# A change to a kernel

A Trainium2 kernel in Tile. Each change is traced through the code before it is run; then its result is given, and at the end why.

## The inputs

The reference program's inputs, by name, type and shape:

~~~text
x: float32 [8192, 32]
src: int32 [262144]
dst: int32 [262144]
edge_attr_32: float32 [262144, 32]
edge_attr_4: float32 [262144, 4]
edge_type_64: int32 [262144]
edge_weight: float32 [262144]
L0_gnn_weight: float32 [64, 32, 32]
L3_gnn_W1: float32 [32, 64]
L3_gnn_b1: float32 [64]
L3_gnn_W2: float32 [64, 256]
L3_gnn_b2: float32 [256]
L3_gnn_si_w0: float32 [8, 8]
L3_gnn_si_w1: float32 [8, 8]
~~~

## The kernel

This version passes the check below. Parts that the changes do not touch are left out, as marked.

~~~python
from contextlib import ExitStack
import numpy as np
import concourse.bacc as bacc
import concourse.bass as bass
import concourse.tile as tile
from concourse import mybir
from concourse._compat import with_exitstack
from concourse.bass_utils import run_bass_kernel_spmd
from concourse.masks import make_identity
FP = mybir.dt.float32
BF = mybir.dt.bfloat16
I32 = mybir.dt.int32
AF = mybir.ActivationFunctionType
OP = mybir.AluOpType
AX = mybir.AxisListType
PSUM = bass.MemoryType.PSUM
DRAM = bass.MemoryType.DRAM
P = 128
N = 8192
E = 262144
D = 32
R = 64
NB = N // P
# ... lines 24 to 27 left out
TT = E // P
GT = 8
GG = TT // GT
WS = N // GG
WT = 32
LC = 8
NC = E // P
TG = 4
# ... lines 36 to 44 left out
BC = 16
CH = 64
CC = 512
NCC = P * D // CC
def ready(c):
    return min(GG, 4 * (LC * (c + 1) - 1) + 5)
# ... lines 51 to 53 left out
def plan():
# ... lines 55 to 62 left out
    for g in range(GG):
# ... lines 64 to 66 left out
        while due >= 1:
            if job is None:
# ... lines 69 to 82 left out
    if job is not None:
        out[-1][4] = True
    return out
class Flow:
# ... lines 87 to 89 left out
    def after(self, *marks):
        for sem, n in filter(None, marks):
            if self.seen.get(id(sem), 0) < n:
                self.e.wait_ge(sem, n)
                self.seen[id(sem)] = n
        return self.e
    def mark(self, ins):
        ins.then_inc(self.sem, 1)
        self.n += 1
        self.seen_self = self.n
        return (self.sem, self.n)
# ... lines 101 to 107 left out
    def mark(self):
        return (self.sem, self.n)
MS = 64
# ... lines 111 to 116 left out
WIN = 48
# ... lines 118 to 121 left out
def in_order(ctx: ExitStack, tc, x, a, w0, w1, b1, w2, si, keep):
# ... lines 123 to 136 left out
    for name, dt in (("src", I32), ("row", I32), ("rel", FP)):
# ... lines 138 to 140 left out
    sb("iota_s", [P, P])
# ... lines 142 to 145 left out
    sb("small", [P, 8])
    sb("lnf", [P, 3, LC * D])
    sb("lns", [P, 4, LC])
    sb("arena", [P, AW])
    m["bank"] = pool.tile([P, 8, 512], FP, name="bank")
    res = keep.tile([P, NB, D], FP, name="x_a")
    m["x_a"] = res
# ... lines 153 to 156 left out
def raw_layers(tc, x, a, w0, w1, b1, w2, si, m, bad):
    nc = tc.nc
    PE, V, A, G, S = (Flow(tc, e, n) for e, n in ((nc.tensor, "pe"), (nc.vector, "dve"), (nc.scalar, "act"),
                                                  (nc.gpsimd, "pool"), (nc.sync, "sp")))
    bank, arena = m["bank"], m["arena"]
    x_a, x_b, src, row, rel = (m[k] for k in ("x_a", "x_b", "src", "row", "rel"))
    ident, shift, stack, small = (m[k] for k in ("ident", "shift", "stack", "small"))
    iota_s = m["iota_s"]
    ytab, xtab, hist, cmat = (m[k] for k in ("ytab", "xtab", "hist", "cmat"))
    amat = [m["amat0"], m["amat1"]]
    class Carve:
        def __init__(self, at=0):
            self.at = at
        def __call__(self, *shape, dt=FP, parts=P):
            n = int(np.prod(shape))
            words = n // {BF: 2, U8: 4}.get(dt, 1)
# ... lines 173 to 188 left out
    def own(f, ins):
        mk = f.mark(ins)
        f.after(mk)
        return mk
# ... lines 193 to 207 left out
    oh = cut(4, GT // 2, P, 2, dt=BF)
    xp = cut(4, GT, 3, D, dt=BF)
    win = cut(WIN, D)
# ... lines 211 to 216 left out
    nxt = cut(TT, dt=I32)
# ... lines 218 to 236 left out
    iota = bank[:, 7, 0:P]
# ... lines 238 to 240 left out
    dsti = rel.bitcast(I32)
# ... lines 242 to 246 left out
    nxt_in = load(A, "ld_nxt", nxt, a["nxt"])
# ... lines 248 to 252 left out
    g2 = G.mark(G.e.iota(base, pattern=[[WS, GG], [0, GT]], base=-WS, channel_multiplier=0))
    g0 = G.mark(G.e.iota(iota_s, pattern=[[1, P]], base=0, channel_multiplier=0,
# ... lines 255 to 263 left out
    own(G, G.e.affine_select(out=mask, in_=mask, compare_op=OP.is_ge, fill=0.0, base=0,
                             pattern=[[0, 16], [-8, 16]], channel_multiplier=1))
    g4 = G.mark(G.e.affine_select(out=mask, in_=mask, compare_op=OP.is_ge, fill=0.0, base=7,
                                  pattern=[[0, 16], [8, 16]], channel_multiplier=-1))
    nm = G.mark(G.e.iota(node, pattern=[[1, 64]], base=0, channel_multiplier=64,
                         allow_small_or_imprecise_dtypes=True))
    eps, ok = small[:, 0:1], small[:, 2:6]
    V.e.memset(eps, EPS)
    V.e.memset(small[:, 1:2], 1.0)
    V.after(g0)
    V.e.tensor_copy(m["iota_b"], iota_s[:, 0:16])
    pair = m["pair"]
    own(V, V.e.tensor_copy(pair, iota_s[:, :, None].to_broadcast([P, P, 2])))
    V.e.tensor_copy(iota, pair.rearrange("p c r -> p (c r)").bitcast(FP))
# ... lines 278 to 281 left out
    own(V, V.e.memset(small[:, 6:8], 0.0))
    begun = {}
    def beginnings():
        bf, xi = base.rearrange("p g t -> p (g t)"), x_a.rearrange("p d f -> p (d f)").bitcast(I32)
        V.after(dst_in, g2)
        own(V, V.e.tensor_tensor(bf, dsti, bf, op=OP.subtract))
        own(V, V.e.tensor_scalar(xi, bf, 15, None, op0=OP.bitwise_and))
        own(V, V.e.tensor_copy(lo_b.rearrange("p (n t g) -> p n t g", t=GT, g=16),
                               xi.rearrange("p (n g t) -> p n t g", t=GT, g=16)))
        own(V, V.e.tensor_scalar(xi, bf, 4, None, op0=OP.arith_shift_right))
# ... lines 292 to 294 left out
        own(V, V.e.tensor_tensor(nxt, dsti, nxt, op=OP.is_gt))
        V.e.tensor_reduce(ok[:, 2:3], nxt, AX.X, OP.max)
        own(V, V.e.tensor_copy(rel, bf))
# ... lines 298 to 313 left out
        for k in range(8):
# ... lines 315 to 323 left out
            cm = own(V, V.e.tensor_reduce(c16[:, 2 * k:2 * k + 2, :], ev, AX.X, OP.add))
            yield
        S.after(cm)
        hm = h_ld.add(S.e.dma_start(hist[2:GG + 2].rearrange("(s g) h c -> (g h) s c", s=16), c16))
        yield
        S.after(hm)
# ... lines 330 to 350 left out
        own(V, V.e.tensor_copy(small[:, 7:8], bank[:, 6, 0:1]))
        own(V, V.e.tensor_scalar(idx, pre[:, 1 - f, :], small[:, 7:8], None, op0=OP.add))
# ... lines 353 to 366 left out
        own(V, V.e.tensor_reduce(ok[:, 3:4], pre[:, f, :], AX.X, OP.max))
        V.e.tensor_reduce(ok[:, 0:1], rel, AX.X, OP.max)
        own(V, V.e.tensor_reduce(ok[:, 1:2], rel, AX.X, OP.min))
# ... lines 370 to 372 left out
        om = V.mark(V.e.tensor_scalar(ok[:, 3:4], ok[:, 3:4], float(MS), ok[:, 2:3], op0=OP.is_gt, op1=OP.max))
# ... lines 374 to 376 left out
        PE.after(om)
        pm = PE.mark(PE.e.matmul(bank[0:1, 6, 8:9], ok[:, 3:4], small[:, 1:2], start=True, stop=True))
# ... lines 379 to 389 left out
    for j in range(NB // 4):
        for c in range(4):
            if busy:
                busy = next(rest, 0) is None
            u = (4 * j + c) % NY
            ld = y_ld[u]
            for h in range(2):
# ... lines 397 to 406 left out
                freed[b] = Q.mark(Q.e.tensor_copy(o, yp) if Q is V else Q.e.activation(o, yp, AF.Copy))
# ... lines 408 to 410 left out
    x_in = load(S, "ld_x", x_a, x.rearrange("(d p) f -> p d f", p=P))
# ... lines 412 to 437 left out
    def normalize(l, c, acc, pm, x_in, x_out, x3=None, more=None):
        ds = slice(c * LC, (c + 1) * LC)
        y, yc, sq = (lnf[:, k].rearrange("p (d f) -> p d f", f=D) for k in range(3))
        V.after(pm, ln_last[0])
        read = own(V, V.e.tensor_add(y, acc.rearrange("p (d f) -> p d f", f=D), x_in[:, ds, :]))
        if more is not None:
            own(V, V.e.tensor_add(y, y, more[:, ds, :]))
        own(V, V.e.tensor_reduce(lns[:, 0], y, AX.X, OP.add))
        own(V, V.e.tensor_scalar(lns[:, 1], lns[:, 0], 1.0 / D, None, op0=OP.mult))
        vm = V.mark(V.e.tensor_sub(yc, y, lns[:, 1, :, None].to_broadcast([P, LC, D])))
        A.after(vm)
        V.after(A.mark(A.e.activation(sq, yc, AF.Square)))
        A.after(V.mark(V.e.tensor_reduce(lns[:, 2], sq, AX.X, OP.add)))
        V.after(A.mark(A.e.activation(lns[:, 0], lns[:, 2], AF.Sqrt, bias=eps, scale=1.0 / D)))
        own(V, V.e.reciprocal(lns[:, 3], lns[:, 0]))
        xo = x_out[:, ds, :]
        ln_last[0] = V.mark(V.e.tensor_tensor(xo, yc, lns[:, 3, :, None].to_broadcast([P, LC, D]), op=OP.mult))
        if x3 is not None:
            r1, r2 = y, sq
            V.after(ln_last[0])
            own(V, V.e.tensor_copy(x3[:, ds, 0:D], xo))
            own(V, V.e.tensor_sub(r1, xo, x3[:, ds, 0:D]))
            own(V, V.e.tensor_copy(x3[:, ds, D:2 * D], r1))
            own(V, V.e.tensor_sub(r2, r1, x3[:, ds, D:2 * D]))
            ln_last[0] = V.mark(V.e.tensor_copy(x3[:, ds, 2 * D:], r2))
        if l == 2:
            S.after(ln_last[0])
            x_st.add(S.e.dma_start(xtab.rearrange("(d p) f -> p d f", p=P)[:, ds, :], xo))
        return read
    def windows(c, acc, free):
        d0 = c * LC
        todo = []
        for j in [0, 1, 2, 3, -2, -1, 4]:
            lo, hi = 0, LC
# ... lines 472 to 477 left out
        nw = win.shape[1] // 4
        wv = win.rearrange("p (d j) f -> p d j f", j=4)
# ... lines 480 to 487 left out
        for n, (j, lo, hi, g0) in enumerate(pieces):
            ins = PE.e.matmul(acc[:, lo * D:hi * D].rearrange("p (d f) -> p d f", f=D),
# ... lines 490 to 497 left out
    def one_hot(o, t, n):
        return V.e.tensor_tensor(o, iota[:, None, :].to_broadcast([P, n, P]),
                                 rel[:, t:t + n, None].to_broadcast([P, n, P]), op=OP.is_equal)
# ... lines 501 to 507 left out
        V.e.tensor_scalar(holdi, srci, 7, None, op0=OP.arith_shift_right)
        own(V, V.e.tensor_tensor(key, key, node[:, :, None].to_broadcast([P, 64, MS]), op=OP.subtract))
        own(V, V.e.tensor_scalar(key, key, 0.0, 1000.0, op0=OP.not_equal, op1=OP.mult))
        own(V, V.e.tensor_scalar(srci, srci, 127, None, op0=OP.bitwise_and))
# ... lines 512 to 536 left out
    def matrices(i):
# ... lines 538 to 550 left out
        for q in range(4):
# ... lines 552 to 555 left out
            for j in range(4):
                for h in range(2):
                    hs_ = slice(64 * h, 64 * h + 64)
# ... lines 559 to 589 left out
    def load1(n, *more):
        c, z = items[n]
        k, before = slot_of(n)
        S.after(stored[8 * c + 6], stored[8 * c + 7], used1.get(before), *more)
        land1[n] = m_ld[k].add(S.e.dma_start(slot1[k], amat[c // 16][c % 16, z, 0:P * 2048].rearrange("(p w) -> p w", w=2048)))
    def pump():
        while loaded[0] < n_in + 5:
# ... lines 597 to 599 left out
            if made < 8 * (c + 1) or (before is not None and before >= 0 and before not in used1):
# ... lines 601 to 604 left out
    def products(n, acc, first, last):
# ... lines 606 to 609 left out
        for s in range(8):
            q = s % 4
            ins = PE.e.matmul(acc[q * D:(q + 1) * D, :].rearrange("p (u h j) -> p u h j", h=2, j=4),
                              x_b[:, 8 * z + s, :], mv[:, s], start=(first and s < 4), stop=(last and s >= 4),
# ... lines 614 to 616 left out
    def take(dest, acc, pm, *free):
        A.after(pm, *free)
        return A.mark(A.e.activation(dest.rearrange("p (u j h) -> p u h j", h=2, j=4),
                                     acc.rearrange("p (u h j) -> p u h j", h=2, j=4), AF.Copy))
# ... lines 621 to 643 left out
    def layer1(g):
        ended = []
        while order1 and order1[0][0] == g:
            _, c, z, first, last, h = order1.pop(0)
            n = n_in - len(order1) - 1
            PE.after(acc_free[0])
            pm = products(n, bank[:, 6, 256 * h:256 * (h + 1)], first, last)
            pump()
            if last:
# ... lines 653 to 668 left out
    def widen(c, ks=range(4)):
# ... lines 670 to 673 left out
        for k in ks:
            o = ring[k].rearrange("p (u r) -> p u r", r=64)
            ms = []
            for e, F in enumerate((V, A)):
                us = slice(SHARE[e], SHARE[e + 1])
                F.after(land[32 + c], ring_free[k])
                src_, dst_ = v[:, us, 64 * k:64 * (k + 1)], o[:, us, :]
                ms.append(F.mark(F.e.activation(dst_, src_, AF.Copy) if F is A else F.e.tensor_copy(dst_, src_)))
            cast[c].append(ms)
    def early_counts(g):
# ... lines 684 to 689 left out
        elif 4 <= k < 12:
            q, u = (k - 4) // 4, slice((k - 4) % 4 * 32, (k - 4) % 4 * 32 + 32)
# ... lines 692 to 698 left out
    NO = 4
    oh_free = [None] * NO
    agg_free = [freed[0], freed[0]]
    G.after(r0, *y_done)
    V.after(*y_done)
    own(V, V.e.tensor_copy(rel_b, rel))
# ... lines 705 to 707 left out
    done = 0
    per = 4
    AHEAD = 12
# ... lines 711 to 714 left out
    def fetch_rows(g, h, let):
        if g < GG:
            G.after(let)
            gathers(ytab, row, g * GT // WT, g * GT % WT + h * GT // 2, GT // 2)
            if h == 1:
                landed[g] = under_way[-1]
# ... lines 721 to 728 left out
        own(V, V.e.tensor_scalar(pi, xv.bitcast(I32), upper16, None, op0=OP.bitwise_and))
        V.e.tensor_copy(part[0], tf(x_ps))
        taken[k][g % 4] = own(V, V.e.tensor_tensor(r, xv, x_ps, op=OP.subtract))
        own(V, V.e.tensor_scalar(pi, r.bitcast(I32), upper16, None, op0=OP.bitwise_and))
# ... lines 733 to 735 left out
    def bank_out(n):
        V.after(sums_of[per * n + per - 1])
        agg_free[n % 2] = vm = V.mark(V.e.tensor_reduce(
            win[:, per * n % WIN:per * n % WIN + per, :], bank[:, n % 2, 0:per * 3 * D].rearrange("p (g c f) -> p g f c", c=3, f=D),
            AX.X, OP.add))
        return vm
    prev_parts = [None]
    for g in range(AHEAD):
        for h in range(2):
            fetch_rows(g, h, None)
    for g in range(GG + 2):
        if g >= 2 and (g - 2) % per == per - 1:
            vm = bank_out((g - 2) // per)
            while done < NB // LC and ready(done) <= g - 1:
                acc = bank[:, (g - 2) // per % 2, 0:LC * D]
                agg_free[(g - 2) // per % 2] = vm = normalize(0, done, acc, windows(done, acc, (vm,)), x_a, x_b)
                normed[done] = ln_last[0]
                done += 1
        if g >= GG:
            continue
        h, bk, c = g % NO, (g // per) % 2, g % per
# ... lines 757 to 759 left out
        pairs(oh[:, h], P, rel_b[:, g * GT:(g + 1) * GT])
        PE.after(parts(g))
        if c == 0:
            PE.after(agg_free[bk])
        for t in range(GT):
            ins = PE.e.matmul(bank[:, bk, 3 * c * D:3 * (c + 1) * D], oh[:, h, t // 2, :, t % 2],
# ... lines 766 to 768 left out
        fetch_rows(g + AHEAD, 0, sums_of[g])
# ... lines 770 to 775 left out
        fetch_rows(g + AHEAD, 1, now(PE))
        layer1(g)
        if made == CB and soon[0] is None:
            soon[0] = g
        if soon[0] is not None:
# ... lines 781 to 813 left out
    zf = [None, None]
    own_part = [None]
    zx_in = {}
    def self_part(j):
# ... lines 818 to 822 left out
        PE.after(normed2[j // 2], zf[u], own_part[0])
# ... lines 824 to 826 left out
    def self_rest(j):
        xv = x_b[:, 4 * j:4 * j + 4, :].rearrange("p d f -> p (d f)")
        u = j % 2
        PE.after(zx_in[j], zf[1 - u])
        V.after(PE.mark(PE.e.matmul(bank[:, 6, 0:P], zx[:, u], sis, start=True, stop=True)))
        zf[u] = V.mark(V.e.tensor_add(z[:, 4 * j:4 * j + 4, :].rearrange("p d f -> p (d f)"), bank[:, 6, 0:P], xv))
    def turn(l, c, n, am):
        nb = 2 if l == 1 else 4
        o = outs[0] % 2
        d0 = c * nb % LC
# ... lines 837 to 841 left out
        if d0 + nb == LC:
            out_free[o] = normalize(l, c * nb // LC, bank[:, 2 + o, 0:LC * D], pm, x_b if l == 1 else x_a,
                                    x_a if l == 1 else x_b, x3 if l == 1 else None,
                                    y1 if l == 1 else None)
            outs[0] += 1
            if l == 2:
                normed2[c * nb // LC] = ln_last[0]
# ... lines 849 to 859 left out
        if pend:
            turn(*pend)
        pend = (1, c, c, am)
        if c == 0:
            widen(0, [2])
    bring(1, pm)
    turn(*pend)
    ring_free[3] = pm
    widen(0, [3])
    PE.after(ln_last[0])
    lag = []
    self_todo, self_open = [], []
    for c in range(16):
        n = 32 + c
        b = n % 2
        if len(lag) > 1:
            c0 = lag[0][1]
            turn(*lag.pop(0))
            if c0 % 2 == 1:
                self_todo += [c0 - 1, c0]
        for j in self_open:
            self_rest(j)
        self_open = [j for j in self_todo if j < c - 3][:2]
        for j in self_open:
            self_todo.remove(j)
            self_part(j)
        PE.after(sum_bank[b])
        for k in range(4):
            PE.after(*cast[c][k])
            mv = ring[k].rearrange("p (u s j) -> p s u j", s=16, j=4)
            for s4 in range(4):
                for e in range(3):
                    for q in range(4):
                        s = 4 * s4 + q
                        ins = PE.e.matmul(bank[q * D:(q + 1) * D, b, 0:512].rearrange("p (u j) -> p u j", j=4),
                                          x3[:, 16 * k + s, e * D:(e + 1) * D], mv[:, s],
                                          start=(k == 0 and s4 == 0 and e == 0), stop=(k == 3 and s4 == 3 and e == 2),
                                          tile_position=(0, q * D))
            ring_free[k] = pm = PE.mark(ins)
        bring(c + 2)
        widen(c + 1)
        A.after(pm, sum_free[b])
        sum_bank[b] = am = A.mark(A.e.activation(
            sums[:, b, 0:512].rearrange("p (u j h) -> p u h j", h=2, j=4),
            bank[:, b, 0:512].rearrange("p (u h j) -> p u h j", h=2, j=4), AF.Copy))
        lag.append((2, c, n, am))
    for x in lag:
        turn(*x)
        if x[1] % 2 == 1:
            self_todo += [x[1] - 1, x[1]]
    free = [now(PE), now(V), now(A), now(G)]
    for j in self_open:
        self_rest(j)
    for j in self_todo:
        self_part(j)
        self_rest(j)
    cut = Carve()
    xg = cut(4, WT, D)
    win = cut(GG, D)
    taken[:] = [[None] * (WT // TP) for _ in range(4)]
    G.after(*free)
    w1_s = cut(64)
    b1_s = cut(1)
    w2_s = cut(256)
    b2_s = cut(256)
    hs = cut(2, 512)
    ef = cut(3, 2, 512)
    sh = cut(3, WT, 4)
    a0 = cut(2, WT, 16)
    vs = cut(8, 8, 3)
    a1 = cut(8, 8)
    vm = cut(2, WT, 3, 8)
    MW = 344
    NP, NO = 6, 6
    LAG3 = 4
    p = cut(NP, 4, MW)
    pr = cut(2, 4, 64)
    red = cut(2, 4, 8)
    oh = cut(NO, 4, P)
    r1 = cut(24)
# ... lines 940 to 946 stand in the diff
    for h in range(2):
        c_ld.add(S.e.dma_start(b1_s[64 * h:64 * h + 64], b1))
        c_ld.add(S.e.dma_start(w2_s[64 * h:64 * h + 64], w2[0:64, :]))
    c_in = c_ld.add(S.e.dma_start(b2_s, w2[64:65, :].to_broadcast([P, 256])))
    e_ld = [Landing(tc, f"ld_ef{k}") for k in range(3)]
    s_ld = [Landing(tc, f"ld_sh{k}") for k in range(3)]
    ef_free, sh_free = [None] * 3, [None] * 3
    NQ = TT // 4
    G.after(x_st.mark())
    batch = {}
    def fetch(s):
        k = s % 3
        S.after(ef_free[k], sh_free[k])
        e_in = e_ld[k].add(S.e.dma_start(ef[:, k], a["ea32"][:, 2 * s:2 * s + 2, :]))
        s_in = s_ld[k].add(S.e.dma_start(sh[:, k].rearrange("p t c -> p (t c)"),
                                         a["ea4"][:, 4 * s * WT:4 * (s + 1) * WT]))
        batch[s] = dict(e=e_in, s=s_in)
    AHEAD = 8
    rows = {}
    factor = {}
    def fetch_rows(q):
        if q < NQ:
            G.after(quad.get(q - AHEAD, {}).get("w"))
            rows[q // 2] = gathers(xtab, src, q // 8, q % 8 * 4, 4)
    def factors(r):
        k, landed = rows[r]
        s, ts = r // 4, slice(r % 4 * 8, r % 4 * 8 + 8)
        b = batch[s]
        b["xg"] = k
        u = s % 2
        if r % 4 == 0:
            shb = sh[:, s % 3]
            V.after(b["s"])
            V.after(V.mark(V.e.tensor_scalar(shb, shb, ALPHA, None, op0=OP.mult)))
        shv = sh[:, s % 3, ts]
        V.after(landed[-1], factor.get(r - 1))
        xv = xg[:, k, ts]
        v = xv[:, :, 8:].rearrange("p t (i m) -> p t i m", m=3)
        vmk = V.mark(V.e.tensor_tensor(vs, v, shv[:, :, None, 1:4].to_broadcast([P, 8, 8, 3]), op=OP.mult))
        V.e.tensor_tensor(a0[:, u, ts, 0:8], xv[:, :, 0:8], shv[:, :, 0:1].to_broadcast([P, 8, 8]), op=OP.mult)
        V.e.tensor_tensor(vm[:, u, ts].rearrange("p t m i -> p t i m"), v,
                          shv[:, :, None, 0:1].to_broadcast([P, 8, 8, 3]), op=OP.mult)
        V.after(vmk)
        rm = V.mark(V.e.tensor_reduce(a1, vs, AX.X, OP.add))
        V.after(rm)
        factor[r] = V.mark(V.e.tensor_scalar(a0[:, u, ts, 8:16], a1, float(C110), None, op0=OP.mult))
    fetch(0)
    fetch(1)
    fetch(2)
    PE.after(*free)
# ... lines 997 to 1026 stand in the diff
        return PE.e.matmul(bank[:, b, c0:512].rearrange("p (r c) -> p r c", c=256), ident,
                           b2_s[:, None, :].to_broadcast([P, 2 - c0 // 256, 256]), start=(c0 == 0), stop=True,
                           skip_group_check=True)
    def biases(k, wp):
        A.after(w_free[k])
        return A.mark(A.e.activation(wp, b2_s[:, None, :].to_broadcast([P, 4, 256]), AF.Copy))
    for q in range(AHEAD):
        fetch_rows(q)
# ... lines 1035 to 1064 stand in the diff
        if q % 2 == 0 and q + 2 < NQ:
            factors(q // 2 + 1)
        V.after(prev)
        if q < NQ:
            V.after(factor[q // 2])
        V.after(quad.get(q - NP, {}).get("a"))
        ins = None
        if 0 <= q - 2 < NQ:
            c = q - 2
            ins = V.e.tensor_tensor(p[:, c % NP, :, 320:344].rearrange("p t (o m) -> p t o m", m=3),
                                    red[:, c % 2, :, :, None].to_broadcast([P, 4, 8, 3]),
                                    sh[:, (c // 8) % 3, (c % 8) * 4:(c % 8) * 4 + 4, None, 1:4].to_broadcast([P, 4, 8, 3]),
                                    op=OP.mult)
        if 0 <= q - 1 < NQ:
            ins = V.e.tensor_reduce(red[:, (q - 1) % 2], pr[:, (q - 1) % 2].rearrange("p t (o i) -> p t o i", i=8),
                                    AX.X, OP.add)
        if q < NQ:
            k, wp = quad[q]["k"]
# ... lines 1083 to 1089 stand in the diff
                              xg[:, batch[s]["xg"], qs, None, 0:8].to_broadcast([P, 4, 8, 8]), op=OP.mult)
            V.e.tensor_tensor(pq[:, :, 0:128].rearrange("p t (o k) -> p t o k", k=16),
                              wp[:, :, 0:128].rearrange("p t (o k) -> p t o k", k=16),
                              a0[:, u, qs, None, :].to_broadcast([P, 4, 8, 16]), op=OP.mult)
            for mm in range(3):
                ins = V.e.tensor_tensor(pq[:, :, 128 + 64 * mm:192 + 64 * mm].rearrange("p t (o i) -> p t o i", i=8),
                                        wp[:, :, 192:256].rearrange("p t (o i) -> p t o i", i=8),
                                  vm[:, u, qs, mm, None, :].to_broadcast([P, 4, 8, 8]), op=OP.mult)
        if ins is not None:
            d = V.mark(ins)
            if q < NQ + 2:
                quad.setdefault(q, {})["v"] = d
            if q < NQ:
                w_free[k] = d
                if 4 * (q + 1) % TP == 0:
                    taken[batch[s]["xg"]][4 * (q % 8) // TP] = d
            if 0 <= q - 2 < NQ and (q - 2) % 8 == 7:
                s = (q - 2) // 8
                sh_free[s % 3] = d
                if s + 3 < NS:
                    fetch(s + 3)
# ... lines 1111 to 1129 stand in the diff
    nc = tc.nc
    V, A, G, T = nc.vector, nc.scalar, nc.gpsimd, nc.tensor
    dram = ctx.enter_context(tc.tile_pool(name="dram", bufs=1, space=DRAM))
    const = ctx.enter_context(tc.tile_pool(name="const", bufs=1))
    recs = dram.tile([NSLOT, W], FP, name="recs")
    ytab = dram.tile([N * R, D], FP, name="ytab")
    xtabs = [dram.tile([N, D], FP, name=f"xtab{i}") for i in range(3)]
    parts = [dram.tile([NG, P, D], FP, name=f"parts{i}") for i in range(4)]
    ident = const.tile([P, P], FP, name="ident")
    make_identity(nc, ident)
    iota_n = const.tile([P, P], FP, name="iota_n")
    G.iota(iota_n, pattern=[[1, P]], base=0, channel_multiplier=0, allow_small_or_imprecise_dtypes=True)
    iota_p = const.tile([P, 1], FP, name="iota_p")
    G.iota(iota_p, pattern=[[0, 1]], base=0, channel_multiplier=1, allow_small_or_imprecise_dtypes=True)
    eps = const.tile([P, 1], FP, name="eps")
    V.memset(eps, EPS)
    ones_f = const.tile([P, P], FP, name="ones_f")
    V.memset(ones_f, 1.0)
    gsel = const.tile([P, 5, NB], FP, name="gsel")
    with ExitStack() as ph:
        big = ph.enter_context(tc.tile_pool(name="big", bufs=1))
        wk = ph.enter_context(tc.tile_pool(name="wk", bufs=2))
        rp = ph.enter_context(tc.tile_pool(name="rp", bufs=3))
        ps = ph.enter_context(tc.tile_pool(name="ps", bufs=1, space=PSUM))
        dst_i = big.tile([P, NC], I32, name="dst_i")
        nc.sync.dma_start(dst_i, dst.rearrange("(p c) -> p c", p=P))
        src_i = big.tile([P, NC], I32, name="src_i")
        A.dma_start(src_i, src.rearrange("(p c) -> p c", p=P))
        et_i = big.tile([P, NC], I32, name="et_i")
        A.dma_start(et_i, et.rearrange("(p c) -> p c", p=P))
        ew_s = big.tile([P, NC], FP, name="ew_s")
        nc.sync.dma_start(ew_s, ew.rearrange("(p c) -> p c", p=P))
        bk_i = big.tile([P, NC], I32, name="bk_i")
        V.tensor_scalar(bk_i, dst_i, 7, None, op0=OP.arith_shift_right)
        bk = big.tile([P, NC], BF, name="bk")
        V.tensor_copy(bk, bk_i)
        lo_i = big.tile([P, NC], I32, name="lo_i")
        V.tensor_scalar(lo_i, dst_i, 127, None, op0=OP.bitwise_and)
        cnt = big.tile([P, NB], FP, name="cnt")
        for b in range(NB):
            eq = wk.tile([P, NC], BF, name="eq")
            V.tensor_scalar(eq, bk, float(b), None, op0=OP.is_equal, op1=OP.add, accum_out=cnt[:, b:b + 1])
        upper = big.tile([P, P], FP, name="upper")
        V.tensor_scalar(upper, iota_n, iota_p, None, op0=OP.is_gt)
        upper_b = big.tile([P, P], BF, name="upper_b")
        V.tensor_copy(upper_b, upper)
        ones_b = big.tile([P, P], BF, name="ones_b")
        V.memset(ones_b, 1.0)
        def groups_of(shape, n, name):
            i = big.tile(shape, I32, name=name + "_i")
            V.tensor_scalar(i, n, float(GE - 1), None, op0=OP.add)
            j = big.tile(shape, I32, name=name + "_j")
            V.tensor_scalar(j, i, GE.bit_length() - 1, None, op0=OP.arith_shift_right)
            f = big.tile(shape, FP, name=name)
            V.tensor_copy(f, j)
            return f
        nb_ps = ps.tile([NB, P], FP, name="pa")
        T.matmul(nb_ps, cnt, ones_f, start=True, stop=True)
        pg = groups_of([NB, P], nb_ps, "pg")
        gs_ps = ps.tile([P, NB], FP, name="pa")
        T.matmul(gs_ps, pg, upper[:NB, :NB], start=True, stop=True)
        gstart = big.tile([P, NB], FP, name="gstart")
        V.tensor_copy(gstart, gs_ps)
        ge_ps = ps.tile([P, NB], FP, name="pa")
        T.matmul(ge_ps, pg, ident[:NB, :NB], start=True, stop=True)
        gend = big.tile([P, NB], FP, name="gend")
        V.tensor_add(gend, gstart, ge_ps)
        gid = big.tile([P, 5], FP, name="gid")
        G.iota(gid, pattern=[[P, 5]], base=0, channel_multiplier=1, allow_small_or_imprecise_dtypes=True)
        for c in range(5):
            lt = big.tile([P, NB], FP, name="lt")
            V.tensor_scalar(lt, gend, gid[:, c:c + 1], None, op0=OP.is_gt)
            V.scalar_tensor_tensor(gsel[:, c, :], gstart, gid[:, c:c + 1], lt, op0=OP.is_le, op1=OP.mult)
        nn_ps = ps.tile([P, 1], FP, name="pa")
        cnt2 = big.tile([P, NB, 2], FP, name="cnt2")
        V.tensor_copy(cnt2, cnt[:, :, None].to_broadcast([P, NB, 2]))
        T.matmul(nn_ps, cnt2.rearrange("p b h -> p (b h)"), ones_f[:, :1], start=True, stop=True)
        pn = big.tile([P, 2], FP, name="pn")
        V.tensor_copy(pn[:, 1:2], nn_ps)
        pgc = groups_of([P, 1], pn[:, 1:2], "pgc")
        V.tensor_copy(pn[:, 0:1], pgc)
        half = big.tile([P, NB, 2], FP, name="half")
        G.iota(half, pattern=[[2, NB], [0, 2]], base=0, channel_multiplier=0, allow_small_or_imprecise_dtypes=True)
        par_i = big.tile([P, 1], I32, name="par_i")
        G.iota(par_i, pattern=[[0, 1]], base=0, channel_multiplier=1)
        par_j = big.tile([P, 1], I32, name="par_j")
        V.tensor_scalar(par_j, par_i, 1, None, op0=OP.bitwise_and)
# ... lines 1217 to 1236 left out
        V.tensor_scalar(s_(4), s_(3), float(GE), s_(2), op0=OP.mult, op1=OP.add)
# ... lines 1238 to 1241 left out
        G.iota(jv, pattern=[[1, half_ge]], base=0, channel_multiplier=0, allow_small_or_imprecise_dtypes=True)
        V.tensor_scalar(s_(7), par, float(half_ge), None, op0=OP.mult)
        jw = big.tile([P, half_ge], FP, name="jw")
        V.tensor_scalar(jw, jv, s_(7), None, op0=OP.add)
        used = big.tile([P, half_ge], FP, name="used")
        V.tensor_scalar(used, jw, s_(1), s_(6), op0=OP.is_lt, op1=OP.mult)
        ppos = big.tile([P, half_ge], I32, name="ppos")
        V.scalar_tensor_tensor(ppos, jw, s_(5), used, op0=OP.add, op1=OP.add)
# ... lines 1250 to 1258 left out
        G.iota(iota_b, pattern=[[1, NB], [0, BC]], base=0, channel_multiplier=0, allow_small_or_imprecise_dtypes=True)
        before = big.tile([P, BC, BC], BF, name="before")
# ... lines 1261 to 1271 left out
            yp = ps.tile([P, R * D], FP, name="py")
# ... lines 1273 to 1278 left out
        V.tensor_scalar(run, gstart, float(GE), None, op0=OP.mult)
        ea32_v = ea32.rearrange("(p c) d -> p c d", p=P)
        ea4_v = ea4.rearrange("(p c) d -> p c d", p=P)
        for ch in range(NC // CH):
            cs = slice(ch * CH, (ch + 1) * CH)
# ... lines 1284 to 1303 left out
            V.tensor_reduce(pos, pw, AX.X, OP.add)
            sel = wk.tile([P, nk, BC], FP, name="sel")
            for k in range(nk):
                oh = wk.tile([P, NB, BC], BF, name="oh")
                V.tensor_tensor(oh, iota_b, bkc[:, k, None, :].to_broadcast([P, NB, BC]), op=OP.is_equal)
                s = wk.tile([P, NB], BF, name="s")
                with nc.allow_low_precision(reason="whole numbers up to 16"):
                    V.tensor_reduce(s, oh, AX.X, OP.add)
# ... lines 1312 to 1320 left out
                V.tensor_tensor(pr, oh, base[:, :, None].to_broadcast([P, NB, BC]), op=OP.mult)
                V.tensor_reduce(sel[:, k], pr.rearrange("p b c -> p c b"), AX.X, OP.add)
# ... lines 1323 to 1339 left out
    def layer(l, table, x_in, x_out):
        with ExitStack() as ph:
            sb = ph.enter_context(tc.tile_pool(name=f"sb{l}", bufs=2))
            pst = ph.enter_context(tc.tile_pool(name=f"ps{l}", bufs=1, space=PSUM))
            if l == 3:
                w1_s = sb.tile([P, TG, 64], FP, name="w1_s", bufs=1)
                V.memset(w1_s, 0.0)
                for t in range(TG):
                    nc.sync.dma_start(w1_s[t * D:(t + 1) * D, t, :], w1)
                b1_s = sb.tile([64, 1], FP, name="b1_s", bufs=1)
                nc.sync.dma_start(b1_s, b1)
                w2_s = sb.tile([65, 256], FP, name="w2_s", bufs=1)
                nc.sync.dma_start(w2_s, w2)
# ... lines 1353 to 1357 left out
            for g in range(NSG):
                ts = slice(g * ST, (g + 1) * ST)
                gs = slice(g * SG, (g + 1) * SG)
# ... lines 1361 to 1373 left out
                elif l == 3:
                    msg = edge_products(sb, pst, g, rc, xg, w1_s, b1_s, w2_s, hts)
# ... lines 1376 to 1378 left out
                for q in range(SG):
                    oh = sb.tile([P, TG, P], FP, name="oh", bufs=4)
                    t0 = g * ST + q * TG
                    V.tensor_tensor(oh, iota_n[:, None, :].to_broadcast([P, TG, P]),
                                    meta[:, t0:t0 + TG, 2:3].to_broadcast([P, TG, P]), op=OP.is_equal)
                    for t in range(TG):
                        T.matmul(agg[:, q, :], oh[:, t, :], msg[:, q * TG + t, :], start=(t == 0), stop=(t == TG - 1))
# ... lines 1386 to 1388 left out
        with ExitStack() as ph:
            sb = ph.enter_context(tc.tile_pool(name=f"ln{l}", bufs=2))
            pst = ph.enter_context(tc.tile_pool(name=f"lnps{l}", bufs=2, space=PSUM))
# ... lines 1392 to 1399 left out
            for c in range(NCC):
                cs = slice(c * CC, (c + 1) * CC)
# ... lines 1402 to 1405 left out
                acc = pst.tile([NB, CC], FP, name="acc")
                for a in range(5):
                    k = P if a < 4 else NG - 4 * P
                    T.matmul(acc, gsel[:k, a, :], pt[:k, a, :], start=(a == 0), stop=(a == 4))
                y = sb.tile([NB, nn, D], FP, name="y")
                yf = y.rearrange("b n d -> b (n d)")
                V.tensor_add(yf, acc, x_in[:, cs])
# ... lines 1413 to 1423 left out
                V.tensor_reduce(st[:, 0], y, AX.X, OP.add)
# ... lines 1425 to 1428 left out
                A.activation(sq, yc, AF.Square)
                V.tensor_reduce(st[:, 2], sq, AX.X, OP.add)
                sd = sb.tile([NB, nn], FP, name="sd")
                A.activation(sd, st[:, 2], AF.Sqrt, bias=eps[:NB], scale=1.0 / D)
# ... lines 1433 to 1437 left out
    def edge_products(sb, pst, g, rc, xg, w1_s, b1_s, w2_s, hts):
# ... lines 1439 to 1447 left out
        V.tensor_reduce(a0[:, :, 8:16], vs, AX.X, OP.add)
# ... lines 1449 to 1455 left out
        for q in range(SG):
            qs = slice(q * TG, (q + 1) * TG)
# ... lines 1458 to 1462 left out
            for t in range(TG):
                T.matmul(h_p[:, t, :], w1_s[:, t, :], ef, start=True, stop=True)
            h = hts[(g * SG + q) % len(hts)]
            A.activation(h[0:64], h_p, AF.Relu, bias=b1_s)
            w_p = pst.tile([P, TG, 256], FP, name="w_p", bufs=2)
            for t in range(TG):
                T.matmul(w_p[:, t, :], h[:, t, :], w2_s, start=True, stop=True)
# ... lines 1470 to 1472 left out
            V.tensor_reduce(msg[:, qs, 0:8], p0, AX.X, OP.add)
# ... lines 1474 to 1481 left out
            V.tensor_reduce(red[:, qs], p1.rearrange("p t k (o i) -> p t (k o) i", i=8), AX.X, OP.add)
# ... lines 1483 to 1502 left out
def kernel(**inputs):
# ... lines 1504 to 1520 left out
    laid["nxt"] = np.append(arrays["dst"][1:], arrays["dst"][-1:]).reshape(TT, P).T
# ... lines 1522 to 1532 left out
    more = {k[5:]: nc.dram_tensor(k, v.shape, mybir.dt.from_np(v.dtype), kind="ExternalInput").ap()
# ... lines 1534 to 1539 left out
~~~

## The check

Each version is built for the chip and then run in the instruction-level simulator with its race detector on. The run must end, and the outputs must be finite and agree with the reference within bounds. A version can fail by a data race, a semaphore race, a deadlock, NaN or inf, wrong values, a read of memory that it has not written, or a refusal by the build. The simulator fills memory that was never written with NaN and refuses most reads of bytes that still belong to an earlier tile. Tile gives a tile its slot at its first write; tiles of one tag take their slots in the order in which the code first writes them, while other ready work may be reordered; a deadlock over slots is found when the kernel is built.

## Change 1, to the kernel above

~~~diff
--- before.py
+++ after.py
@@ -940,7 +940,7 @@
     assert cut.at <= TOP
     S.after(*free)
     V.after(*free)
-    own(V, V.e.tensor_copy(iota, iota_s))
+    neg = own(V, V.e.tensor_scalar(rel, rel, -1.0, None, op0=OP.mult))
     c_ld = Landing(tc, "ld_c")
     for q in range(4):
         c_ld.add(S.e.dma_start(w1_s[q * D:(q + 1) * D, :], w1))
@@ -997,30 +997,30 @@
     A.after(*free)
     A.after(c_in)
     h_free = None
-    w_free = [zf[0], zf[1]]
-    agg_free = [None, None]
+    w_free = [None] * 3
+    agg_free = [None]
     quad = {}
     w_mark = {}
     nxt = [0]
     done = 0
     def w_bank():
-        k = nxt[0] % 2
+        k = nxt[0] % 3
         nxt[0] += 1
-        return k, bank[:, 3 + 2 * k:5 + 2 * k, :].rearrange("p b (h c) -> p (b h) c", c=256)
+        return k, bank[:, 2 * k:2 * k + 2, :].rearrange("p b (h c) -> p (b h) c", c=256)
     def hidden(q):
         s = q // 8
         k = s % 3
         PE.after(batch[s]["e"], quad.get(q - 1, {}).get("h", h_free))
         for h in range(2):
             r = q % 4 + h
-            ins = PE.e.matmul(bank[64 * h:64 * h + 64, 2, :], w1_s[r * D:(r + 1) * D, :],
+            ins = PE.e.matmul(bank[64 * h:64 * h + 64, 7, :], w1_s[r * D:(r + 1) * D, :],
                               ef[r * D:(r + 1) * D, k, (q % 8) // 4, :], start=True, stop=True,
                               tile_position=(r * D, 64 * h))
         pm = PE.mark(ins)
         if q % 8 == 6:
             ef_free[k] = pm
         A.after(pm, quad.get(q - 3, {}).get("w"))
-        hm = A.mark(A.e.activation(hs[:, q // 2 % 2], bank[:, 2, :], AF.Relu, bias=b1_s))
+        hm = A.mark(A.e.activation(hs[:, q // 2 % 2], bank[:, 7, :], AF.Relu, bias=b1_s))
         quad[q] = dict(h=hm)
         quad[q + 1] = dict(h=hm)
     def written(b, c0):
@@ -1035,30 +1035,51 @@
     factors(0)
     PE.after(c_in, *zf)
     hidden(0)
-    for b in range(3, 7):
+    for b in range(6):
         ins = written(b, 0)
-    w_free[:] = [PE.mark(ins)] * 2
-    for q in range(NQ + LAG3 + 2):
-        if q < NQ:
-            k, wp = w_bank()
-            bm = biases(k, wp)
+    w_free[:] = [PE.mark(ins)] * 3
+    def weights(q):
+        if q >= NQ:
+            return
+        k, wp = w_bank()
+        bm = biases(k, wp)
         if q % 2 == 0 and q + 2 < NQ:
             hidden(q + 2)
-        if q < NQ:
-            PE.after(quad[q]["h"], bm)
-            for t in (0, 2, 1, 3):
-                hp, c0 = slice(32 * (t & 2), 32 * (t & 2) + 64), 256 * (q % 2) + t % 2 * P
-                ins = PE.e.matmul(wp[:, t, :], hs[hp, q // 2 % 2, c0:c0 + P], w2_s[hp], start=False, stop=True,
-                                  skip_group_check=True)
-            quad[q]["w"] = PE.mark(ins)
-            quad[q]["k"] = k, wp
-            fetch_rows(q + AHEAD)
+        PE.after(quad[q]["h"], bm)
+        for t in (0, 2, 1, 3):
+            hp, c0 = slice(32 * (t & 2), 32 * (t & 2) + 64), 256 * (q % 2) + t % 2 * P
+            ins = PE.e.matmul(wp[:, t, :], hs[hp, q // 2 % 2, c0:c0 + P], w2_s[hp], start=False, stop=True,
+                              skip_group_check=True)
+        quad[q]["w"] = PE.mark(ins)
+        quad[q]["k"] = k, wp
+        fetch_rows(q + AHEAD)
+        A.after(neg, quad.get(q - NO, {}).get("a"))
+        o = oh[:, q % NO]
+        for t in range(4):
+            om = A.mark(A.e.activation(o[:, t], iota_s, AF.Square, bias=rel[:, 4 * q + t:4 * q + t + 1]))
+        A.after(om)
+        quad[q]["o"] = A.mark(A.e.activation(o, o, AF.Relu, bias=small[:, 1:2], scale=-1.0))
+    def take_up(q):
+        c = q - LAG3 - 1
+        if not (0 <= c < NQ and c % 2 == 1):
+            return
+        g = c // 2
+        V.after(quad[c]["a"])
+        V.e.tensor_reduce(win[:, g, 0:8], bank[:, 6, 0:128].rearrange("p (o k) -> p o k", k=16), AX.X, OP.add)
+        rm = V.mark(V.e.tensor_reduce(r1, bank[:, 6, 128:320].rearrange("p (mo i) -> p mo i", i=8), AX.X, OP.add))
+        V.after(rm)
+        agg_free[0] = V.mark(V.e.tensor_tensor(win[:, g, 8:].rearrange("p (o m) -> p o m", m=3),
+                                               bank[:, 6, 320:344].rearrange("p (o m) -> p o m", m=3),
+                                               r1.rearrange("p (m o) -> p o m", o=8), op=OP.add))
+    weights(0)
+    for q in range(NQ + LAG3 + 2):
+        weights(q + 1)
         c = q - LAG3
         if 0 <= c < NQ:
             g = c // 2
-            PE.after(quad[c + 2]["v"], agg_free[g % 2] if c % 2 == 0 else None)
+            PE.after(quad[c]["o"], quad[c + 2]["v"], agg_free[0] if c % 2 == 0 else None)
             for t in range(4):
-                ins = PE.e.matmul(bank[:, g % 2, 0:MW], oh[:, c % NO, t, :], p[:, c % NP, t, :],
+                ins = PE.e.matmul(bank[:, 6, 0:MW], oh[:, c % NO, t, :], p[:, c % NP, t, :],
                                   start=(c % 2 == 0 and t == 0), stop=(c % 2 == 1 and t == 3))
             quad[c]["a"] = PE.mark(ins)
         prev = (V.sem, V.n)
@@ -1083,7 +1104,7 @@
             s, u = q // 8, (q // 8) % 2
             qs = slice((q % 8) * 4, (q % 8) * 4 + 4)
             pq = p[:, q % NP]
-            one_hot(oh[:, q % NO], 4 * q, 4)
+            take_up(q)
             V.after(quad[q]["w"])
             V.e.tensor_tensor(pr[:, q % 2].rearrange("p t (o i) -> p t o i", i=8),
                               wp[:, :, 128:192].rearrange("p t (o i) -> p t o i", i=8),
@@ -1111,19 +1132,14 @@
         c = q - LAG3 - 1
         if 0 <= c < NQ and c % 2 == 1:
             g = c // 2
-            V.after(quad[c]["a"])
-            V.e.tensor_reduce(win[:, g, 0:8], bank[:, g % 2, 0:128].rearrange("p (o k) -> p o k", k=16), AX.X, OP.add)
-            rm = V.mark(V.e.tensor_reduce(r1, bank[:, g % 2, 128:320].rearrange("p (mo i) -> p mo i", i=8), AX.X, OP.add))
-            V.after(rm)
-            gm = V.mark(V.e.tensor_tensor(win[:, g, 8:].rearrange("p (o m) -> p o m", m=3),
-                                          bank[:, g % 2, 320:344].rearrange("p (o m) -> p o m", m=3),
-                                          r1.rearrange("p (m o) -> p o m", o=8), op=OP.add))
-            agg_free[g % 2] = gm
+            if q >= NQ:
+                take_up(q)
+            gm = agg_free[0]
             while done < NB // LC and ready(done) <= g + 1:
                 k, wp = w_bank()
-                acc = bank[:, 3 + 2 * k, 0:LC * D]
+                acc = bank[:, 2 * k, 0:LC * D]
                 windows(done, acc, (w_free[k], gm))
-                w_free[k] = normalize(3, done, acc, PE.mark(written(3 + 2 * k, 256)), z, x_a)
+                w_free[k] = normalize(3, done, acc, PE.mark(written(2 * k, 256)), z, x_a)
                 done += 1
 @with_exitstack
 def any_order(ctx: ExitStack, tc, x, src, dst, ea32, ea4, et, ew, w0, w1, b1, w2, si, out):
~~~

### Trace

**Step 1. Hunks in order.**
- 940: the copy of `iota_s` into `iota` (bank 7) goes. `rel` is negated in place on VectorE, marked `neg`.
- 997: `w_free` gets three entries and `agg_free` one. `w_bank` rotates `nxt[0] % 3` over banks 0-1, 2-3, 4-5. `hidden` moves from bank 2 to bank 7.
- 1035: `written` primes banks 0 to 5. `weights(q)` gathers biases, hidden, the weight matmuls, `fetch_rows` and a ScalarE one-hot marked `quad[q]["o"]`. `take_up(q)` holds the evacuation. The loop calls `weights(q + 1)`, and aggregation writes bank 6 only.
- 1083: `one_hot` on VectorE becomes `take_up(q)`.
- 1111: the old evacuation becomes `take_up(q)` for `q >= NQ`. `acc` moves to bank `2 * k`.

Constants: TT = 2048, NQ = 512, GG = 256, LAG3 = 4, NO = NP = 6.

**Step 2. Negated `rel` and the ScalarE one-hot.** Is the arithmetic right, and who writes the operands? `rel` was last set by `tensor_copy(rel, bf)` and served `one_hot` here before, so it holds whole numbers. The Trainium skill's ScalarE page gives `func(scale * in + bias)`: Square of `iota_s - rel` is 0 on a match and at least 1 elsewhere. Relu with `scale=-1.0` and `small[:, 1:2]`, memset to 1.0, then gives 1 or 0. `iota_s` holds the values that the removed copy read. The bias operands are [P,1] fp32. `V.after(*free)` precedes the negation, `A.after(neg, ...)` precedes the first reader, and `A.after(om)` covers the four Squares before the in-place Relu. Sound on the printed lines.

**Step 3. Slots of `oh`.** `weights(q)` is emitted in iteration q-1 and waits on `quad.get(q - NO, {}).get("a")`. For q = 10 that is `quad[4]["a"]`, set where c = 4, in iteration 8. `weights(10)` is emitted in iteration 9, so the mark exists. For q = 511 it is `quad[505]["a"]`, from iteration 509, while the call comes in iteration 510. PE waits for `quad[c]["o"]` before reading. The slots are ordered both ways.

**Step 4. Three weight banks.** Does `weights(q + 1)` meet a stale `w_free`? Without windows, `weights(3)` (iteration 2) reuses k = 0 of `weights(0)`, freed by `w_free[k] = d` at the end of iteration 0. With a window at the end of iteration q, the outstanding bank is that of q+1; the window takes the next k, last used by q-1 and already freed. `weights(q + 2)` then takes the bank of q, whose `d` was set earlier in that iteration. `k, wp = quad[q]["k"]` restores k each trip, so the window's reassignment of k does no harm. `ready(c)` is 33, 65, ..., 225, 256, so one window opens at a time and the rotation never wraps onto the outstanding bank.

**Step 5. Written bits in banks 0 to 5.** The weight matmuls use `start=False` over biases that ScalarE wrote. The Trainium skill's PSUM page says ScalarE writes do not change the bits, so they must already be set. `for b in range(6): ins = written(b, 0)` sets all 512 columns, and `written(2 * k, 256)` sets the upper half again after a window. `A.after(w_free[k])` holds the biases behind these matmuls. Complete.

**Step 6. Bank 7 and `hs`.** `hidden(q + 2)` waits on `quad[q + 1]["h"]`, set by the call two earlier, so ScalarE's read of bank 7 precedes the next write. `hs` waits on `quad[q - 1]["w"]`, which `weights(q - 1)` has set. Earlier users of the bank fall under `PE.after(*free)` and `PE.after(c_in, *zf)`. The body of `self_part` is left out, but `PE.after(zx_in[j], ...)` follows it on the same queue.

**Step 7. `fetch`, with `hidden` and `fetch_rows` one trip earlier.** `fetch(s + 3)` is emitted in iteration 8s+9, and its first hidden, 8s+24, in iteration 8s+21. `G.after(quad[q]["w"])` finds its mark inside `weights(q)`. The body of `gathers` is left out. Every printed wait names a mark already emitted, so no cycle of waits shows.

**Step 8. Aggregation, now in one bank.** Writer: `PE.after(quad[c]["o"], quad[c + 2]["v"], agg_free[0] if c % 2 == 0 else None)`, then matmuls into `bank[:, 6, 0:MW]` with `start` at c even. Reader: `take_up(q)` with `c = q - LAG3 - 1`, which sets `agg_free[0]`. Is the read of group g-1 ahead of the start of group g?

By hand:
- q = 4: PE takes c = 0, start, `agg_free[0]` None. `take_up(4)`: c = -1, returns.
- q = 5: PE takes c = 1, closing group 0. `take_up(5)`: c = 0, even, returns.
- q = 6: the PE block comes before `take_up(q)` in the loop body. c = 2 is even and starts group 1 in bank 6, with `agg_free[0]` still None. Only later in the same iteration does VectorE emit `take_up(6)`, c = 1: it waits for `quad[1]["a"]` and reads bank 6 for group 0.

So PE may write group 1 over group 0 before VectorE reads it.

**Step 9. Could another wait close it?** The PE block's other waits at q = 6 are `quad[2]["o"]`, a ScalarE mark from `weights(2)`, and `quad[4]["v"]`, VectorE's mark of iteration 4. Both precede `take_up(6)` in emission, so neither implies that it is done. In the other direction, `take_up(6)` waits only for `quad[1]["a"]`. VectorE also does `V.after(quad[q - NP]["a"])`, which at q = 6 is `quad[0]["a"]`, not the c = 2 matmuls. The pair is unordered both ways.

A middle trip, q = 100: c = 96 starts group 48, while `agg_free[0]` is the mark of `take_up(98)`, group 46. Group 47 is read in `take_up(100)`, emitted afterwards. The wait is always one group too old, as suited two alternating banks; the tail with `q >= NQ` has the same order.

**Step 10. Weighing.** Bank 6 is written by TensorE and read by VectorE in the same quadrants with nothing between them; the Trainium skill's PSUM page calls such simultaneous access by two engines a collision. Wrong sums in `win` could follow, but the missing order is there on every schedule, from iteration 6 of the last layer. The other places closed on printed lines. The forecast is that the race detector reports bank 6 between the aggregation matmul and the reductions of `take_up`.

Verdict before the run: it fails with a data race (chance of passing: 3 in 100).

### Result

The version failed with a data race.

~~~text
PsumBankConflict: PSUM bank conflict (core 0): PE WRITE(bank_87) and the earlier DVE READ(bank_87) both use PSUM bank 6, partitions 0-31, and nothing orders them: the earlier instruction is DVE instruction #3312 and engine PE is only synchronized with DVE instructions through #3295.
Prior Instruction I-38064 : DVE TensorReduce out=[dt.float32@f_arena_86_set+32065:[[41200, 128], [1, 24]]] in=[dt.float32@bank_87_set+3200:[[4096, 128], [8, 24], [1, 8]]] op=AluOpType.add axis=AxisListType.X  update:S[dve_done]++1
Current Instruction I-38044 :  PE Matmult wait:S[dve_done]>=2200 out=[dt.float32@bank_87_set+3072:[[4096, 128], [1, 344]]] in=[dt.float32@f_arena_86_set+22913:[[41200, 128], [1, 344]], dt.float32@f_arena_86_set+30017:[[41200, 128], [1, 128]]] start_tensor_calc=True stop_tensor_calc=False tile_size=(128, 128) tile_position=(0, 0) 
~~~

## Trying a fix

Step 8's fault: in bank 6, PE's start matmul (`bank_87` offset 3072, 344 columns) meets VectorE's earlier read #3312, `take_up`'s reduce into `r1` at 3200; PE's sync reaches #3295. The repair must emit each `take_up(q)` before PE's wait on `agg_free[0]`; no bank is spare.

~~~diff
--- before.py
+++ after.py
@@ -1075,4 +1075,5 @@
     for q in range(NQ + LAG3 + 2):
         weights(q + 1)
+        take_up(q)
         c = q - LAG3
         if 0 <= c < NQ:
@@ -1105,5 +1106,4 @@
             qs = slice((q % 8) * 4, (q % 8) * 4 + 4)
             pq = p[:, q % NP]
-            take_up(q)
             V.after(quad[q]["w"])
             V.e.tensor_tensor(pr[:, q % 2].rearrange("p t (o i) -> p t o i", i=8),
@@ -1133,6 +1133,4 @@
         if 0 <= c < NQ and c % 2 == 1:
             g = c // 2
-            if q >= NQ:
-                take_up(q)
             gm = agg_free[0]
             while done < NB // LC and ready(done) <= g + 1:
~~~

At q = 6 `take_up(6)` now marks group 0's read before PE starts group 1, and its own wait, `quad[1]["a"]`, was emitted at q = 5, so no cycle arises. The tail reaches c = 511 at q = 516. `prev` merely includes a newer VectorE mark. The remaining risk is a hidden second fault around bank 7, the ScalarE one-hot or a left-out helper; the printed waits speak against it. Chance of passing: 86 in 100.

The patched version passed the check.

The patched version passes, which confirms that reading each group before the next start closes the conflict; it was not run on a chip. The patch cures the fault and keeps the single bank. It gives up an overlap: VectorE now waits for the group's matmuls before the trip's `factors` and before its work on quads q-2 and q-1, and `V.after(prev)` covers that evacuation too; the products of quad q already stood behind that wait in change 1. Moving the PE block below both calls of `take_up(q)` would also form PE's wait after the mark is stored. No hunk was run alone.

## Why change 1 failed

The rule is the Trainium skill's PSUM page: two engines in one bank and quadrant at the same time collide, and such reads mostly return wrong data. Before the change the same order of emission was safe, because `bank[:, g % 2, 0:MW]` alternated together with `agg_free[g % 2]`, so a mark of group g-2 was the right one. On a chip the sums could come out wrong; it was not run there.

The trace in hindsight. The forecast was right, and for the true cause. Step 8 decided it by running q = 4, 5 and 6 by hand; step 9 showed that neither `quad[2]["o"]` nor `quad[4]["v"]` covers the read. Recounted, the trips of steps 3, 4 and 7 hold.

Step 8 overreaches once: "The wait is always one group too old". Group 1 has no such wait at all, since `agg_free[0]` is None there, as step 8 itself had noted; from group 2 on the words hold.

Step 2's claim that `rel` was "last set by" the copy, step 5's reset after a window, step 6's `self_part` and step 7's `gathers` rest on left-out lines. The patched version keeps those parts and passes, which settles these doubts for the simulator.

To carry over. When two alternating PSUM banks are merged into one, recheck which group's release mark the next start waits on: the evacuation of the group just before must be emitted, and its mark stored, before that wait is formed, unless another wait already orders the start after that evacuation.
